# A change to a kernel

A Trainium2 kernel in raw Bass. Each change is traced through the code before it is run; then its result is given, and at the end why.

## The inputs

From the reference program:

~~~python
kernel_name = 'mk_gnn_resnorm_d1_gnn_r32_957e03'
_drawn_inputs = setup_inputs
def setup_inputs(seed: int=0):
    np.random.seed(seed)
    _w = jnp.asarray
    def _rec_inputs():
        import jax
        import jax.numpy as jnp
        _gk = jax.random.key(seed)
        x = -0.000202 + 1 * jax.random.normal(jax.random.fold_in(_gk, 1), (50000, 128), jnp.float32)
        src = jax.random.randint(jax.random.fold_in(_gk, 2), (50000,), 0, 50000, jnp.int32)
        dst = jnp.minimum((50000 * jax.random.uniform(jax.random.fold_in(_gk, 3), (50000,)) ** 2.0).astype(jnp.int32), 49999)
        _o = jnp.argsort(dst, stable=True)
        src = src[_o]
        dst = dst[_o]
        edge_weight = jax.random.uniform(jax.random.fold_in(_gk, 12), (50000,), jnp.float32, 0.0, 0.999998)
        return (x, src, dst, edge_weight)
    x, src, dst, edge_weight = _rec_inputs()
    def _L0_gnn_setup():
        import jax, jax.numpy as jnp
        import numpy as np
        N, E, H = (50000, 25000, 128)
        LN_EPS = 1e-05
        def layer_norm(x, gamma, beta):
            mu = jnp.mean(x, axis=-1, keepdims=True)
            var = jnp.mean((x - mu) ** 2, axis=-1, keepdims=True)
            return (x - mu) * jax.lax.rsqrt(var + LN_EPS) * gamma + beta
        key = jax.random.key(seed)
        ks = jax.random.split(key, 8)
        sc = 1.0 / np.sqrt(2 * H)
        return {'x': jax.random.normal(ks[0], (N, H), dtype=jnp.float32), 'edge_index': jax.random.randint(ks[1], (2, E), 0, N, dtype=jnp.int64), 'edge_weights': jax.random.uniform(ks[2], (E,), dtype=jnp.float32), 'msg_w': jax.random.normal(ks[3], (2 * H, H), dtype=jnp.float32) * sc, 'msg_b': jnp.zeros((H,), jnp.float32), 'msg_g': jnp.ones((H,), jnp.float32), 'msg_beta': jnp.zeros((H,), jnp.float32), 'upd_w': jax.random.normal(ks[4], (2 * H, H), dtype=jnp.float32) * sc, 'upd_b': jnp.zeros((H,), jnp.float32), 'upd_g': jnp.ones((H,), jnp.float32), 'upd_beta': jnp.zeros((H,), jnp.float32), 'gate_w': jax.random.normal(ks[5], (H, 1), dtype=jnp.float32) / np.sqrt(H), 'gate_b': jnp.zeros((1,), jnp.float32)}
    _L0_gnn_all = _L0_gnn_setup()
    _L0_gnn_in = {k: v for k, v in _L0_gnn_all.items() if k in ('msg_w', 'msg_b', 'msg_g', 'msg_beta', 'upd_w', 'upd_b', 'upd_g', 'upd_beta', 'gate_w', 'gate_b')}
    del _L0_gnn_all
    return {'x': x, 'src': src, 'dst': dst, 'edge_weight': edge_weight, 'L0_gnn_msg_w': _L0_gnn_in['msg_w'], 'L0_gnn_msg_b': _L0_gnn_in['msg_b'], 'L0_gnn_msg_g': _L0_gnn_in['msg_g'], 'L0_gnn_msg_beta': _L0_gnn_in['msg_beta'], 'L0_gnn_upd_w': _L0_gnn_in['upd_w'], 'L0_gnn_upd_b': _L0_gnn_in['upd_b'], 'L0_gnn_upd_g': _L0_gnn_in['upd_g'], 'L0_gnn_upd_beta': _L0_gnn_in['upd_beta'], 'L0_gnn_gate_w': _L0_gnn_in['gate_w'], 'L0_gnn_gate_b': _L0_gnn_in['gate_b']}
def setup_inputs(seed=0):
    import zlib
    import numpy as np
    out = dict(_drawn_inputs(seed))
    spreads = {'L0_gnn_msg_b': (0.0, 0.8),
     'L0_gnn_msg_g': (1.0, 0.6),
     'L0_gnn_msg_beta': (0.0, 0.8),
     'L0_gnn_upd_b': (0.0, 0.1),
     'L0_gnn_upd_g': (1.0, 0.2),
     'L0_gnn_upd_beta': (0.0, 0.297)}
    factors = {}
    for name, (base, spread) in spreads.items():
        noise = np.random.default_rng([zlib.crc32(name.encode()), seed]).standard_normal(out[name].shape)
        drawn = base * np.exp(spread * noise) if base else spread * noise
        out[name] = jnp.asarray(drawn.astype(out[name].dtype))
    for name, factor in factors.items():
        out[name] = (out[name] * factor).astype(out[name].dtype)
    return out
~~~

## The kernel

This version passes the check below. Parts that the changes do not touch are left out, as marked.

~~~python
import numpy as np
import concourse.bass as bass
from concourse import mybir
from contextlib import ExitStack
P = 128
F32 = mybir.dt.float32
BF16 = mybir.dt.bfloat16
I32 = mybir.dt.int32
ALU = mybir.AluOpType
ACT = mybir.ActivationFunctionType
AX = mybir.AxisListType
EPS = 1e-5
COUNT_EPS = 1e-8
def build(nc, x, src, dst, edge_w, msg_w, msg_b, msg_g, msg_beta, upd_w, upd_b, upd_g, upd_beta, gate_w, gate_b, out):
    N, H = x.shape
    E = src.shape[0]
    assert H == P
    BODY = 8
    PAIRS = BODY // 2
    BODIES = -(-E // (P * BODY))
    TILES = BODIES * BODY
    BE = P * BODY
    REST = E - (BODIES - 1) * BE
    LAG = 7
    ROW = H + 1
    SPACE = P * TILES
    TROWS = SPACE + BE
    assert SPACE >= N + P and 0 < REST <= BE and BE == 1024
    LATER = 1.0 / 1024
    ZC = 16
    ZROWS = TROWS // (P * ZC)
    assert ZROWS * P * ZC == TROWS
    GT = 8
    GN = GT * P
    GROUPS = -(-N // GN)
    assert GROUPS == BODIES
    UT = 2
    UNITS = PAIRS * GROUPS
    DELAY = 2 * PAIRS
    PEELED = 5
    XRING = 8
    DEPTH = 9
    table = nc.dram_tensor("table", [TROWS, ROW], F32).ap()
    ctx = ExitStack()
    with ctx:
        def sb(name, shape, dt=F32):
            return ctx.enter_context(nc.sbuf_tensor(name, shape, dt))
        def sem(name):
            return ctx.enter_context(nc.semaphore(name))
        ident = sb("ident", [P, P])
        order = sb("order", [P, P])
        ones3 = sb("ones3", [3, P], BF16)
        zeros = sb("zeros", [P, ZROWS * ROW])
        eps_c = sb("eps_c", [P, 1])
        zero_c = sb("zero_c", [P, 1])
        spare_row = sb("spare_row", [P, 1])
        msg_raw = sb("msg_raw", [P, 2, H])
        msg_wg = sb("msg_wg", [P, 2, 2 * H])
        upd_raw = sb("upd_raw", [P, 2, H])
        upd_wg = sb("upd_wg", [P, 2, 2 * H])
        reverse = sb("reverse", [BODIES, BODIES])
        gate_w_b = sb("gate_w_b", [P, H])
        gate_b_b = sb("gate_b_b", [P, 1])
        neg_mean = sb("neg_mean", [P, 6])
        gains = sb("gains", [P, 2, H])
        betas = sb("betas", [P, 2, H])
        ones_c = sb("ones_c", [P, 1])
        bias_raw = sb("bias_raw", [1, 2, H])
        bias_m = sb("bias_m", [1, 2 * H])
        bias_u = sb("bias_u", [1, 2 * H])
        part_m = sb("part_m", [1, 3, 2 * H], BF16)
        part_u = sb("part_u", [1, 3, 2 * H], BF16)
        bias3_m = sb("bias3_m", [3, 2 * H], BF16)
        bias3_u = sb("bias3_u", [3, 2 * H], BF16)
        src_raw = sb("src_raw", [BODIES, BE], I32)
        dst_raw = sb("dst_raw", [BODIES, BE], I32)
        raw3 = sb("raw3", [BODIES, 3, BE])
        bound_t = sb("bound_t", [P, TILES])
        worst = sb("worst", [P, 2])
        redo_f = sb("redo_f", [1, 1])
        redo = sb("redo", [1, 4], I32)
        src_t = sb("src_t", [P, TILES + BODY], I32)
        dst_t = sb("dst_t", [P, TILES + BODY], I32)
        w_t = sb("w_t", [P, TILES + BODY])
        key_t = sb("key_t", [P, TILES + BODY])
        above_t = sb("above_t", [P, TILES + BODY])
        dgat_t = sb("dgat_t", [P, TILES + BODY])
        src_i = sb("src_i", [P, BODY], I32)
        dst_i = sb("dst_i", [P, BODY], I32)
        key_s = sb("key_s", [P, 2, BODY])
        above_s = sb("above_s", [P, 2, BODY])
        w_s = sb("w_s", [P, 2, BODY])
        rows = sb("rows", [P, BODY, 2, H])
        xT = sb("xT", [P, 2, 4 * P])
        same = sb("same", [P, 4, P])
        dup = sb("dup", [P, BODY])
        pick = sb("pick", [P, BODY])
        scat_i = sb("scat_i", [P, BODY], I32)
        sumsq = sb("sumsq", [P, BODY])
        std = sb("std", [P, BODY])
        rstd = sb("rstd", [P, BODY])
        junk = sb("junk", [P, 2, P])
        z = sb("z", [P, 4, P])
        em = sb("em", [P, 4, P])
        stage = sb("stage", [P, BODY, ROW])
        x_early = sb("x_early", [P, 2, GT, H])
        dot_junk = sb("dot_junk", [P, GT, H])
        dots = sb("dots", [P, 2, GT])
        gates = sb("gates", [P, GROUPS * GT])
        xg = sb("xg", [P, XRING, UT, H])
        tg = sb("tg", [P, XRING, UT, ROW])
        cnt = sb("cnt", [P, 4, 3, UT])
        mg = sb("mg", [P, 4, UT, H])
        nT = sb("nT", [P, 2, 2 * UT, P])
        hg = sb("hg", [P, 4, UT, H])
        yg = sb("yg", [P, 4, UT, H])
        og = sb("og", [P, 4, UT, H])
        nsq = sb("nsq", [P, UT, H])
        ss_u = sb("ss_u", [P, 4, UT])
        std_u = sb("std_u", [P, 4, UT])
        rstd_u = sb("rstd_u", [P, 4, UT])
        gate = sb("gate", [P, 2, GT])
        keep = sb("keep", [P, 2, GT])
        stats = sb("stats", [P, 2, UT, 6])
        mv = sb("mv", [P, 4, UT, 2])
        std_o = sb("std_o", [P, 4, UT])
        rstd_o = sb("rstd_o", [P, 4, UT])
        psum = ctx.enter_context(nc.psum_tensor("psum", [P, 8, 512], F32))
        bank = [psum[:, i, :] for i in range(8)]
        XTb, Yb, Db, Ab = bank[0:4]
        XTn, Yn = bank[4:6], bank[6:8]
        loaded_idx = sem("loaded_idx")
        loaded_w = sem("loaded_w")
        filled = sem("filled")
        setup_step = sem("setup_step")
        zeroed = sem("zeroed")
        consts = sem("consts")
        setup = sem("setup")
        parts_ready = sem("parts_ready")
        bias_placed = sem("bias_placed")
        idx_staged = sem("idx_staged")
        key_staged = sem("key_staged")
        gathered = [sem(f"gathered{u}") for u in range(BODY)]
        transposed = sem("transposed")
        xT_ready = sem("xT_ready")
        y_ready = sem("y_ready")
        squared = sem("squared")
        std_ready = sem("std_ready")
        same_made = sem("same_made")
        picked = sem("picked")
        scat_ready = sem("scat_ready")
        rstd_made = sem("rstd_made")
        z_made = sem("z_made")
        em_made = sem("em_made")
        summed = sem("summed")
        staged = sem("staged")
        scattered = sem("scattered")
        raw_f = sem("raw_f")
        turned = sem("turned")
        tabled = sem("tabled")
        redo_ready = sem("redo_ready")
        redo_summed = sem("redo_summed")
        early_loaded = [sem(f"early_loaded{i}") for i in range(2)]
        padded = sem("padded")
        dots_made = sem("dots_made")
        gates_made = sem("gates_made")
        unit_loaded = [sem(f"unit_loaded{i}") for i in range(XRING)]
        cnt_step = sem("cnt_step")
        scale_ready = sem("scale_ready")
        mean_made = sem("mean_made")
        n_transposed = sem("n_transposed")
        n_xT = sem("n_xT")
        n_y = sem("n_y")
        n_squared = sem("n_squared")
        n_std = sem("n_std")
        n_rstd = sem("n_rstd")
        n_gate = sem("n_gate")
        n_z = sem("n_z")
        n_h = sem("n_h")
        n_sum = sem("n_sum")
        n_stats = sem("n_stats")
        n_mv = sem("n_mv")
        o_std = sem("o_std")
        o_rstd = sem("o_rstd")
        o_done = sem("o_done")
        stored = [sem(f"stored{i}") for i in range(4)]
        block = ctx.enter_context(nc.Block())
        def await_next(eng, sem, count, due, by):
            if isinstance(count, int):
                eng.wait_ge(sem, count)
            else:
                eng.wait_ge(sem, due)
                eng.reg_add(due, due, by)
        def bodies(eng, body, turn=None):
            for i in range(PEELED):
                body(i, i % 2)
            with eng.Fori(0, (BODIES - PEELED) // 2) as h:
                body(2 * h + PEELED, 1)
                body(2 * h + (PEELED + 1), 0)
        def tail(turn):
            for j in range(PAIRS * BODIES - DELAY, UNITS + DEPTH):
                turn(j, j % XRING)
        def once_more(eng, unit, prepare=None, finish=None):
            eng.wait_ge(redo_ready, 4)
            flag = eng.value_load(redo[0:1, 0:1])
            with eng.If(flag > 0):
                if prepare:
                    prepare()
                with eng.Fori(0, GROUPS // 2) as h:
                    for a in range(2):
                        for k in range(PAIRS):
                            s = (PAIRS * (GROUPS + a) + k) % XRING
                            unit(2 * PAIRS * h + (UNITS + PAIRS * a + k), s, 2 * h + a)
                for k in range(PAIRS):
                    unit(2 * UNITS - PAIRS + k, (2 * UNITS - PAIRS + k) % XRING, GROUPS - 1)
                if finish:
                    finish()
        def there(n):
            return not isinstance(n, int) or 0 <= n < UNITS
        def reused(n, ring):
            return not isinstance(n, int) or n >= ring
        def filled_to(n, slot, ring, by):
            return by // ring * (n - slot) + by
        def unit_rows(a, base, kk):
            return a[bass.ds(base, GN), :].rearrange("(p c h) n -> p c (h n)", c=PAIRS, h=UT)[:, kk, :]
        @block.sync
        def _(sp):
            sp.wait_ge(padded, 2)
            for t, a in ((src_raw, src), (dst_raw, dst)):
                sp.dma_start(t[0:BODIES - 1, :], a[0:E - REST].rearrange("(b e) -> b e", e=BE)).then_inc(loaded_idx, 16)
                sp.dma_start(t[BODIES - 1:BODIES, 0:REST], a[E - REST:E].rearrange("(b e) -> b e", b=1)).then_inc(loaded_idx, 16)
            sp.wait_ge(padded, 3)
            sp.dma_start(raw3[0:BODIES - 1, 2, :], edge_w[0:E - REST].rearrange("(b e) -> b e", e=BE)).then_inc(loaded_idx, 16)
            sp.dma_start(raw3[BODIES - 1:BODIES, 2, 0:REST], edge_w[E - REST:E].rearrange("(b e) -> b e", b=1)).then_inc(loaded_idx, 16)
            sp.wait_ge(filled, 1)
            zview = table.rearrange("(p c r) n -> p c (r n)", c=ZC, r=ZROWS)
            for c in range(ZC):
                sp.dma_start(zview[:, c, :], zeros[:, :]).then_inc(zeroed, 16)
            sp.wait_ge(parts_ready, 6)
            for j in range(3):
                sp.dma_start(bias3_m[j:j + 1, :], part_m[:, j, :]).then_inc(bias_placed, 16)
                sp.dma_start(bias3_u[j:j + 1, :], part_u[:, j, :]).then_inc(bias_placed, 16)
            def base_of(m):
                if isinstance(m, int):
                    return max(N - GN * (m + 1), 0)
                return sp.snap(m * -GN + (N - GN))
            def load_early(m, a, base):
                if not isinstance(m, int) or m >= 2:
                    sp.wait_ge(dots_made, GT * (m - 1))
                sp.dma_start(x_early[:, a, :, :].rearrange("p t n -> p (t n)"),
                             x[bass.ds(base, GN), :].rearrange("(p t) n -> p (t n)", t=GT)).then_inc(early_loaded[a], 16)
            def load(n, q, table_base, base, scattered_to=None):
                if reused(n, XRING):
                    used = n - 7 if isinstance(n, int) else sp.snap(n - 7)
                if q % PAIRS == 0 and scattered_to is not None:
                    sp.wait_ge(scattered, scattered_to)
                if reused(n, XRING):
                    sp.wait_ge(n_sum, used)
                sp.dma_start(tg[:, q, :, :].rearrange("p t n -> p (t n)"), unit_rows(table, table_base, q % PAIRS)).then_inc(unit_loaded[q], 16)
                sp.dma_start(xg[:, q, :, :].rearrange("p t n -> p (t n)"), unit_rows(x, base, q % PAIRS)).then_inc(unit_loaded[q], 16)
            def last_stores(n):
                for c in range(n - 4, n):
                    sp.wait_ge(stored[c % 4], filled_to(c, c % 4, 4, 16))
            def store(n, q, last, base):
                sp.wait_ge(o_done, n + 1)
                if last and q % PAIRS == 0:
                    last_stores(n)
                sp.dma_start(unit_rows(out, base, q % PAIRS),
                             og[:, q % 4, :, :].rearrange("p t n -> p (t n)")).then_inc(stored[q % 4], 16)
            def turn(j, q, i, bases):
                if there(j):
                    if q % PAIRS == 0 and not (isinstance(j, int) and j in (0, UNITS - PAIRS)):
                        sp.reg_sub(table_row, table_row, table_step)
                    last = isinstance(j, int) and j >= UNITS - PAIRS
                    load(j, q, table_last if last else sp.snap(table_row), bases[0], 16 * BODY * (i - 1))
                if there(j - 9):
                    back = 5 if q % PAIRS == 0 else 4
                    store(j - 9, (q - 9) % XRING, isinstance(i, int) and i - back == GROUPS - 1, bases[back - 3])
            load_early(0, 0, base_of(0))
            load_early(1, 1, base_of(1))
            sp.wait_ge(redo_ready, 4)
            table_row = sp.alloc_register("table_row")
            sp.reg_mov(table_row, sp.value_load(redo[0:1, 1:2], min_val=0, max_val=SPACE))
            table_step = sp.value_load(redo[0:1, 2:3], min_val=0, max_val=GN)
            table_last = sp.value_load(redo[0:1, 3:4], min_val=0, max_val=SPACE)
            def body(i, a):
                bases = base_of(i - 2), base_of(i - 4), base_of(i - 5), base_of(i + 1)
                for k in range(PAIRS):
                    turn(PAIRS * i + (k - DELAY), (PAIRS * a + k) % XRING, i, bases)
                    if k == 0 and (not isinstance(i, int) or 1 <= i < GROUPS - 1):
                        load_early(i + 1, 1 - a, bases[3])
            for i in range(PEELED):
                body(i, i % 2)
            with sp.Fori(0, (BODIES - PEELED) // 2 - 1) as h:
                body(2 * h + PEELED, 1)
                body(2 * h + (PEELED + 1), 0)
            for i in range(BODIES - 2, BODIES):
                body(i, i % 2)
            tail(lambda j, q: turn(j, q, j // PAIRS + 2, (base_of(j // PAIRS), base_of(j // PAIRS - 2), base_of(j // PAIRS - 3))))
            last_stores(UNITS)
            def unit(n, q, m):
                if q % PAIRS == 0:
                    again[0] = base_of(m)
                load(n, q, again[0], again[0])
                store(n, q, isinstance(m, int), again[0])
            again = [None]
            once_more(sp, unit, finish=lambda: last_stores(2 * UNITS))
        @block.gpsimd
        def _(pool):
            slot_used = pool.alloc_register("slot_used")
            before = pool.alloc_register("before")
            pool.reg_mov(slot_used, BODY * PEELED - BODY + 1)
            pool.reg_mov(before, 16 * (BODY * PEELED - LAG))
            nc.gpsimd.memset(src_raw[:, :], 0).then_inc(padded, 1)
            nc.gpsimd.memset(dst_raw[:, :], N + P - 1).then_inc(padded, 1)
            nc.gpsimd.memset(raw3[:, 2, :], 0.0).then_inc(padded, 1)
            nc.gpsimd.memset(reverse[:, :], 0.0).then_inc(consts, 1)
            nc.gpsimd.memset(ident[:, :], 0.0).then_inc(consts, 1)
            nc.gpsimd.memset(order[:, :], 1.0).then_inc(consts, 1)
            pool.wait_ge(consts, 3)
            nc.gpsimd.affine_select(out=reverse[:, :], in_=reverse[:, :], compare_op=ALU.not_equal, fill=1.0,
                                    base=1 - BODIES, pattern=[[1, BODIES]], channel_multiplier=1).then_inc(consts, 1)
            nc.gpsimd.affine_select(out=ident[:, :], in_=ident[:, :], compare_op=ALU.not_equal, fill=1.0,
                                    base=0, pattern=[[-1, P]], channel_multiplier=1).then_inc(consts, 1)
            nc.gpsimd.affine_select(out=order[:, :], in_=order[:, :], compare_op=ALU.is_ge, fill=LATER,
                                    base=0, pattern=[[1, P]], channel_multiplier=-1).then_inc(consts, 1)
            nc.gpsimd.iota(spare_row[:, :], pattern=[[0, 1]], base=N, channel_multiplier=1,
                           allow_small_or_imprecise_dtypes=True).then_inc(consts, 1)
            nc.gpsimd.iota(bound_t[:, :].rearrange("p (m u) -> p m u", u=BODY), pattern=[[-GN, BODIES], [0, BODY]],
                           base=N, channel_multiplier=0, allow_small_or_imprecise_dtypes=True).then_inc(consts, 1)
            def gather(i, u):
                first = isinstance(i, int) and i == 0
                if u % 4 == 0:
                    pool.wait_ge(idx_staged, 2 * i + (u // 4 + 1))
                if not first:
                    await_next(pool, transposed, BODY * i + (u - BODY + 1), slot_used, 1)
                for j, idx in ((0, src_i), (1, dst_i)):
                    nc.gpsimd.indirect_dma_start(
                        rows[:, u, j, :], None, x, bass.IndirectOffsetOnAxis(ap=idx[:, u:u + 1], axis=0)
                    ).then_inc(gathered[u], 16)
            def scatter(i, u):
                pool.wait_ge(staged, PAIRS * i + (u // 2 + 1))
                pool.wait_ge(scat_ready, 2 * (PAIRS * i + (u // 2 + 1)))
                if isinstance(i, int) and i == 0 and u == 0:
                    pool.wait_ge(zeroed, 16 * ZC)
                else:
                    await_next(pool, scattered, 16 * (BODY * i + u), before, 16)
                nc.gpsimd.indirect_dma_start(
                    table, bass.IndirectOffsetOnAxis(ap=scat_i[:, u:u + 1], axis=0), stage[:, u, :], None,
                    compute_op=ALU.add).then_inc(scattered, 16)
            def body(i, a):
                for u in range(BODY):
                    if u >= LAG:
                        scatter(i, u - LAG)
                    elif not isinstance(i, int) or i > 0:
                        scatter(i - 1, u - LAG + BODY)
                    gather(i, u)
            bodies(pool, body)
            for u in range(BODY - LAG, BODY):
                scatter(BODIES - 1, u)
        @block.tensor
        def _(pe):
            pe.wait_ge(consts, 4)
            for c, b in ((1, XTb), (0, Yb), (2, Db)):
                if c == 2:
                    pe.wait_ge(loaded_idx, 96)
                else:
                    pe.wait_ge(raw_f, 2 - c)
                for u in range(BODY):
                    last = nc.tensor.matmul(b[:, u * BODIES:(u + 1) * BODIES], raw3[:, c, u * P:(u + 1) * P],
                                            reverse[:, :], start=True, stop=True)
                last.then_inc(turned, 1)
            pe.wait_ge(setup, 1)
            nc.tensor.matmul(Ab[0:1, 2 * P:2 * P + 1], worst[:, 1:2], ones_c[:, :], start=True, stop=True).then_inc(redo_summed, 1)
            pe.wait_ge(consts, 8)
            pe.wait_ge(bias_placed, 96)
            pe.wait_ge(tabled, 3)
            def transposes(i, k, a):
                s = PAIRS * i + k
                first = isinstance(s, int) and s == 0
                if k == 0:
                    pe.wait_ge(key_staged, i + 1)
                if not first:
                    pe.wait_ge(same_made, 2 * s)
                for h in range(2):
                    u = 2 * k + h
                    nc.tensor.transpose(Db[:, h * P:(h + 1) * P], key_s[:, a, u:u + 1].broadcast_to([P, P]), ident[:, :])
                if not first:
                    pe.wait_ge(xT_ready, s)
                for h in range(2):
                    u = 2 * k + h
                    pe.wait_ge(gathered[u], 32 * i + 32)
                    for j in range(2):
                        last = nc.tensor.transpose(XTb[:, (2 * h + j) * P:(2 * h + j + 1) * P], rows[:, u, j, :], ident[:, :])
                    last.then_inc(transposed, 1)
            def products(i, k):
                s = PAIRS * i + k
                b = k % 2
                pe.wait_ge(xT_ready, s + 1)
                if not (isinstance(s, int) and s == 0):
                    pe.wait_ge(z_made, 2 * s)
                for h in range(2):
                    o = Yb[:, h * 2 * H:(h + 1) * 2 * H]
                    nc.tensor.matmul(o, ones3[:, :], bias3_m[:, :], start=True, stop=False)
                    nc.tensor.matmul(o, xT[:, b, 2 * h * P:(2 * h + 1) * P], msg_wg[:, 0, :], start=False, stop=False)
                    last = nc.tensor.matmul(o, xT[:, b, (2 * h + 1) * P:(2 * h + 2) * P], msg_wg[:, 1, :], start=False, stop=True)
                last.then_inc(y_ready, 1)
            def sums(s, b):
                pe.wait_ge(em_made, 2 * s + 2)
                if not isinstance(s, int) or s >= 1:
                    pe.wait_ge(staged, s)
                for h in range(2):
                    q = 2 * b + h
                    last = nc.tensor.matmul(Ab[:, h * P:(h + 1) * P], same[:, q, :], em[:, q, :], start=True, stop=True)
                last.then_inc(summed, 1)
            def unit_transposes(n, q):
                pe.wait_ge(unit_loaded[q], filled_to(n, q, XRING, 32))
                pe.wait_ge(mean_made, n + 1)
                if reused(n, 2):
                    pe.wait_ge(n_xT, n - 1)
                for t in range(UT):
                    nc.tensor.transpose(XTn[q % 2][:, 2 * t * P:(2 * t + 1) * P], xg[:, q, t, :], ident[:, :])
                    last = nc.tensor.transpose(XTn[q % 2][:, (2 * t + 1) * P:(2 * t + 2) * P], mg[:, q % 4, t, :], ident[:, :])
                last.then_inc(n_transposed, 1)
            def unit_products(n, q):
                pe.wait_ge(n_xT, n + 1)
                if reused(n, 2):
                    pe.wait_ge(n_z, n - 1)
                for t in range(UT):
                    o = Yn[q % 2][:, t * 2 * H:(t + 1) * 2 * H]
                    nc.tensor.matmul(o, ones3[:, :], bias3_u[:, :], start=True, stop=False)
                    nc.tensor.matmul(o, nT[:, q % 2, 2 * t, :], upd_wg[:, 0, :], start=False, stop=False)
                    last = nc.tensor.matmul(o, nT[:, q % 2, 2 * t + 1, :], upd_wg[:, 1, :], start=False, stop=True)
                last.then_inc(n_y, 1)
            def body(i, a):
                for k in range(PAIRS):
                    n = PAIRS * i + (k - DELAY - 3)
                    q = (PAIRS * a + k - 3) % XRING
                    transposes(i, k, a)
                    if there(n):
                        unit_transposes(n, q)
                    if not (isinstance(i, int) and i == 0 and k == 0):
                        sums(PAIRS * i + (k - 1), (k - 1) % 2)
                    products(i, k)
                    if there(n):
                        unit_products(n, q)
            bodies(pe, body)
            sums(PAIRS * BODIES - 1, 1)
            def unit(n, q, m=None):
                unit_transposes(n, q)
                unit_products(n, q)
            def turn(j, q):
                if there(j - 3):
                    unit(j - 3, (q - 3) % XRING)
            tail(turn)
            once_more(pe, unit)
        @block.scalar
        def _(act):
            act.dma_start(msg_raw[:, :, :], msg_w.rearrange("(a p) n -> p a n", p=P)).then_inc(loaded_w, 16)
            act.dma_start(upd_raw[:, :, :], upd_w.rearrange("(a p) n -> p a n", p=P)).then_inc(loaded_w, 16)
            act.dma_start(gate_w_b[:, :], gate_w.rearrange("n a -> a n").broadcast_to([P, H])).then_inc(loaded_w, 16)
            for j, (g, b) in enumerate(((msg_g, msg_beta), (upd_g, upd_beta))):
                act.dma_start(gains[:, j, :], g.rearrange("(a n) -> a n", a=1).broadcast_to([P, H])).then_inc(loaded_w, 16)
                act.dma_start(betas[:, j, :], b.rearrange("(a n) -> a n", a=1).broadcast_to([P, H])).then_inc(loaded_w, 16)
            act.dma_start(bias_raw[:, 0, :], msg_b.rearrange("(a n) -> a n", a=1)).then_inc(loaded_w, 16)
            act.dma_start(bias_raw[:, 1, :], upd_b.rearrange("(a n) -> a n", a=1)).then_inc(loaded_w, 16)
            act.dma_start(gate_b_b[:, :], gate_b.rearrange("(a n) -> a n", a=1).broadcast_to([P, 1])).then_inc(loaded_w, 16)
            act.wait_ge(setup, 1)
            def evacuate(i, k):
                s = PAIRS * i + k
                act.wait_ge(transposed, 2 * s + 2)
                if not isinstance(s, int) or s >= 2:
                    act.wait_ge(y_ready, s - 1)
                nc.scalar.activation(xT[:, k % 2, :], XTb[:, :], ACT.Copy).then_inc(xT_ready, 1)
            def variances(i, k):
                s = PAIRS * i + k
                act.wait_ge(y_ready, s + 1)
                if not isinstance(s, int) or s >= 1:
                    act.wait_ge(squared, 2 * s)
                for h in range(2):
                    u = 2 * k + h
                    nc.scalar.activation(junk[:, h, :], Yb[:, h * 2 * H:h * 2 * H + H], ACT.Square,
                                         accum_out=sumsq[:, u:u + 1]).then_inc(squared, 1)
                act.wait_ge(squared, 2 * s + 2)
                nc.scalar.activation(std[:, 2 * k:2 * k + 2], sumsq[:, 2 * k:2 * k + 2], ACT.Sqrt, bias=eps_c[:, :],
                                     scale=1.0 / H).then_inc(std_ready, 1)
            def sums(s, k):
                act.wait_ge(summed, s + 1)
                if not isinstance(s, int) or s >= PAIRS:
                    act.wait_ge(scattered, 32 * s + 16 * (2 - BODY))
                nc.scalar.activation(stage[:, 2 * k:2 * k + 2, 0:H], Ab[:, 0:2 * P].rearrange("p (h n) -> p h n", h=2),
                                     ACT.Copy).then_inc(staged, 1)
            def make_gates(m, a):
                act.wait_ge(dots_made, GT * m + GT)
                nc.scalar.activation(gates[:, bass.ds(GT * m, GT)], dots[:, a, :], ACT.Sigmoid,
                                     bias=gate_b_b[:, :]).then_inc(gates_made, 1)
            def evacuate_unit(n, q):
                act.wait_ge(n_transposed, n + 1)
                if reused(n, 2):
                    act.wait_ge(n_y, n - 1)
                nc.scalar.activation(nT[:, q % 2, :, :].rearrange("p t n -> p (t n)"), XTn[q % 2][:, :], ACT.Copy).then_inc(n_xT, 1)
            def variances_unit(n, q):
                act.wait_ge(n_y, n + 1)
                if reused(n, 4):
                    act.wait_ge(n_std, n - 3)
                if reused(n, 1):
                    act.wait_ge(n_squared, UT * n)
                for t in range(UT):
                    nc.scalar.activation(nsq[:, t, :], Yn[q % 2][:, 2 * t * H:2 * t * H + H], ACT.Square,
                                         accum_out=ss_u[:, q % 4, t:t + 1]).then_inc(n_squared, 1)
                act.wait_ge(n_squared, UT * n + UT)
                if reused(n, 4):
                    act.wait_ge(n_rstd, n - 3)
                nc.scalar.activation(std_u[:, q % 4, :], ss_u[:, q % 4, :], ACT.Sqrt, scale=1.0 / H, bias=eps_c[:, :]).then_inc(n_std, 1)
            def gated(n, q, m):
                act.wait_ge(n_z, n + 1)
                act.wait_ge(n_gate, 2 * m + 2)
                for t in range(UT):
                    c = UT * (q % PAIRS) + t
                    last = nc.scalar.activation(hg[:, q % 4, t, :], hg[:, q % 4, t, :], ACT.Relu,
                                                scale=gate[:, q // PAIRS, c:c + 1])
                last.then_inc(n_h, 1)
            def std_out(n, q):
                act.wait_ge(n_mv, n + 1)
                if reused(n, 4):
                    act.wait_ge(o_rstd, n - 3)
                nc.scalar.activation(std_o[:, q % 4, :], mv[:, q % 4, :, 1], ACT.Sqrt, bias=eps_c[:, :]).then_inc(o_std, 1)
            def body(i, a):
                for k in range(PAIRS):
                    j = PAIRS * i + (k - DELAY)
                    q = PAIRS * a + k
                    evacuate(i, k)
                    if there(j - 5):
                        gated(j - 5, (q - 5) % XRING, i - 4 if k == 0 else i - 3)
                    if k == 1 and not (isinstance(i, int) and i == 0):
                        make_gates(i - 1, 1 - a)
                    if there(j - 3):
                        evacuate_unit(j - 3, (q - 3) % XRING)
                    if not (isinstance(i, int) and i == 0 and k == 0):
                        sums(PAIRS * i + (k - 1), (k - 1) % PAIRS)
                    variances(i, k)
                    if there(j - 7):
                        std_out(j - 7, (q - 7) % XRING)
                    if there(j - 3):
                        variances_unit(j - 3, (q - 3) % XRING)
            bodies(act, body)
            sums(PAIRS * BODIES - 1, PAIRS - 1)
            make_gates(GROUPS - 1, (GROUPS - 1) % 2)
            def turn(j, q):
                if there(j - 5):
                    gated(j - 5, (q - 5) % XRING, (j - 5) // PAIRS)
                if there(j - 7):
                    std_out(j - 7, (q - 7) % XRING)
                if there(j - 3):
                    evacuate_unit(j - 3, (q - 3) % XRING)
                    variances_unit(j - 3, (q - 3) % XRING)
            tail(turn)
            def unit(n, q, m):
                evacuate_unit(n, q)
                variances_unit(n, q)
                gated(n, q, m + GROUPS)
                std_out(n, q)
            once_more(act, unit)
        @block.vector
        def _(dve):
            stats_made = dve.alloc_register("stats_made")
            dve.reg_mov(stats_made, PAIRS * PEELED - DELAY - 6 + 1)
            done = [0]
            step = setup_step
            def link(ins):
                done[0] += 1
                ins.then_inc(step, 1)
                dve.wait_ge(step, done[0])
            nc.vector.memset(zeros[:, :], 0.0).then_inc(filled, 1)
            link(nc.vector.memset(ones3[:, :], 1.0))
            link(nc.vector.memset(ones_c[:, :], 1.0))
            link(nc.vector.memset(eps_c[:, :], EPS))
            dve.wait_ge(loaded_idx, 96)
            nc.vector.tensor_copy(raw3[:, 1, :], dst_raw[:, :]).then_inc(raw_f, 1)
            nc.vector.tensor_copy(raw3[:, 0, :], src_raw[:, :]).then_inc(raw_f, 1)
            dve.wait_ge(consts, 8)
            def tiles_in_order(b):
                return b[:, 0:TILES].rearrange("p (u m) -> p m u", u=BODY)
            def whole(t):
                return t[:, 0:TILES].rearrange("p (m u) -> p m u", u=BODY)
            for t in (dgat_t, src_t, key_t, w_t, above_t):
                link(nc.vector.memset(t[:, TILES:], 0))
            dve.wait_ge(turned, 1)
            nc.vector.tensor_copy(whole(key_t), tiles_in_order(XTb)).then_inc(tabled, 1)
            dve.wait_ge(tabled, 1)
            link(nc.vector.tensor_scalar(dgat_t[:, 0:TILES], key_t[:, 0:TILES], float(N - 1), None, ALU.min))
            dve.wait_ge(turned, 2)
            nc.vector.tensor_copy(whole(src_t), tiles_in_order(Yb)).then_inc(tabled, 1)
            dve.wait_ge(tabled, 2)
            def stage_idx(i, h):
                lo = BODY * i + 4 * h
                nc.vector.tensor_copy(src_i[:, 4 * h:4 * h + 4], src_t[:, bass.ds(lo, 4)])
                nc.vector.tensor_copy(dst_i[:, 4 * h:4 * h + 4], dgat_t[:, bass.ds(lo, 4)]).then_inc(idx_staged, 1)
            stage_idx(0, 0)
            stage_idx(0, 1)
            dve.wait_ge(turned, 3)
            nc.vector.tensor_copy(whole(w_t), tiles_in_order(Db)).then_inc(tabled, 1)
            link(nc.vector.tensor_scalar(above_t[:, 0:TILES], key_t[:, 0:TILES], spare_row[:, :], None, ALU.subtract))
            link(nc.vector.tensor_tensor(bound_t[:, :], dgat_t[:, 0:TILES], bound_t[:, :], ALU.subtract))
            link(nc.vector.tensor_reduce(worst[:, 0:1], bound_t[:, :], AX.X, ALU.max))
            link(nc.vector.tensor_scalar(worst[:, 1:2], worst[:, 0:1], 0.0, None, ALU.is_ge))
            dve.wait_ge(loaded_w, 16 * 10)
            for j, (raw, cen) in enumerate(((msg_raw, msg_wg), (upd_raw, upd_wg))):
                for a in range(2):
                    c = 2 * j + a
                    link(nc.vector.tensor_reduce(neg_mean[:, c:c + 1], raw[:, a, :], AX.X, ALU.add))
                    link(nc.vector.tensor_scalar(neg_mean[:, c:c + 1], neg_mean[:, c:c + 1], -1.0 / H, None, ALU.mult))
                    link(nc.vector.tensor_scalar(cen[:, a, 0:H], raw[:, a, :], neg_mean[:, c:c + 1], None, ALU.add))
                    link(nc.vector.tensor_tensor(cen[:, a, H:2 * H], cen[:, a, 0:H], gains[:, j, :], ALU.mult))
            for j, row in enumerate((bias_m, bias_u)):
# ... lines 616 to 620 left out
            made = 0
            for row, parts in ((bias_m, part_m), (bias_u, part_u)):
                for j in range(3):
                    made = made + 1
                    nc.vector.tensor_copy(parts[:, j, :], row[:, :]).then_inc(parts_ready, 1)
                    dve.wait_ge(parts_ready, made)
                    link(nc.vector.tensor_tensor(row[:, :], row[:, :], parts[:, j, :], ALU.subtract))
            nc.vector.memset(zero_c[:, :], 0.0).then_inc(setup, 1)
# ... lines 629 to 646 left out
            def mean(n, q):
                dve.wait_ge(scale_ready, n + 1)
                if reused(n, 4):
                    dve.wait_ge(n_transposed, n - 3)
                for t in range(UT):
                    last = nc.vector.tensor_scalar(mg[:, q % 4, t, :], tg[:, q, t, 0:H], cnt[:, q % 4, 2, t:t + 1], None, ALU.mult)
                last.then_inc(mean_made, 1)
            def group_gates(m, a, again):
                if again or not isinstance(m, int) or m >= 2:
                    dve.wait_ge(n_sum, PAIRS * (m - 1) + (UNITS if again else 0))
                if not again:
                    dve.wait_ge(gates_made, m + 1)
                these = gates[:, bass.ds(GT * m, GT)]
                nc.vector.tensor_copy(gate[:, a, :], these).then_inc(n_gate, 1)
                nc.vector.tensor_scalar(keep[:, a, :], these, -1.0, 2.0, ALU.mult, ALU.add).then_inc(n_gate, 1)
            def root_update(n, q):
                dve.wait_ge(n_std, n + 1)
                if reused(n, 4):
                    dve.wait_ge(n_z, n - 3)
                nc.vector.reciprocal(rstd_u[:, q % 4, :], std_u[:, q % 4, :]).then_inc(n_rstd, 1)
            def norm_update(n, q):
                dve.wait_ge(n_rstd, n + 1)
                if reused(n, 4):
                    dve.wait_ge(n_sum, n - 3)
                for t in range(UT):
                    last = nc.vector.scalar_tensor_tensor(
                        hg[:, q % 4, t, :], Yn[q % 2][:, (2 * t + 1) * H:(2 * t + 2) * H], rstd_u[:, q % 4, t:t + 1],
                        betas[:, 1, :], ALU.mult, ALU.add)
                last.then_inc(n_z, 1)
            def residual(n, q, m):
                dve.wait_ge(n_h, n + 1)
                dve.wait_ge(n_gate, 2 * m + 2)
                if reused(n, 4):
                    dve.wait_ge(o_done, n - 3)
                for t in range(UT):
                    c = UT * (q % PAIRS) + t
                    last = nc.vector.scalar_tensor_tensor(
                        yg[:, q % 4, t, :], xg[:, q, t, :], keep[:, q // PAIRS, c:c + 1], hg[:, q % 4, t, :], ALU.mult, ALU.add)
                last.then_inc(n_sum, 1)
            def moments(n, q):
                if reused(n, 2):
                    dve.wait_ge(n_mv, n - 1)
                dve.wait_ge(n_sum, n + 1)
                for t in range(UT):
                    last = nc.vector.bn_stats(stats[:, q % 2, t, :], yg[:, q % 4, t, :])
                last.then_inc(n_stats, 1)
            def aggregate(n, q):
                if reused(n, 4):
                    dve.wait_ge(o_done, n - 3)
                await_next(dve, n_stats, n + 1, stats_made, 1)
                for t in range(UT):
                    last = nc.vector.bn_aggr(mv[:, q % 4, t, :], stats[:, q % 2, t, :])
                last.then_inc(n_mv, 1)
            def root_out(n, q):
                dve.wait_ge(o_std, n + 1)
                if reused(n, 4):
                    dve.wait_ge(o_done, n - 3)
                nc.vector.reciprocal(rstd_o[:, q % 4, :], std_o[:, q % 4, :]).then_inc(o_rstd, 1)
            def norm_out(n, q):
                dve.wait_ge(o_rstd, n + 1)
                if reused(n, 4):
                    dve.wait_ge(stored[q % 4], filled_to(n - 4, q % 4, 4, 16))
                for t in range(UT):
                    last = nc.vector.tensor_scalar(og[:, q % 4, t, :], yg[:, q % 4, t, :], mv[:, q % 4, t, 0:1],
                                                   rstd_o[:, q % 4, t:t + 1], ALU.subtract, ALU.mult)
                last.then_inc(o_done, 1)
            def gate_dots(m, a, k):
                if k == 0:
                    dve.wait_ge(early_loaded[a], filled_to(m, a, 2, 16))
                    if not isinstance(m, int) or m >= 2:
                        dve.wait_ge(gates_made, m - 1)
                    if not isinstance(m, int) or m >= 1:
                        dve.wait_ge(dots_made, GT * m)
                for t in (2 * k, 2 * k + 1):
                    nc.vector.scalar_tensor_tensor(dot_junk[:, t, :], x_early[:, a, t, :], 1.0, gate_w_b[:, :], ALU.mult, ALU.mult,
                                                   accum_out=dots[:, a, t:t + 1]).then_inc(dots_made, 1)
            def stage_keys(i, a):
                if not isinstance(i, int) or i >= 2:
                    dve.wait_ge(em_made, BODY * (i - 1))
                    dve.wait_ge(scat_ready, BODY * (i - 1))
                lo = BODY * i
                nc.vector.tensor_copy(above_s[:, a, :], above_t[:, bass.ds(lo, BODY)])
                nc.vector.tensor_copy(w_s[:, a, :], w_t[:, bass.ds(lo, BODY)])
                nc.vector.tensor_copy(key_s[:, a, :], key_t[:, bass.ds(lo, BODY)]).then_inc(key_staged, 1)
# ... lines 731 to 830 left out
_INS = ["x", "src", "dst", "edge_weight", "L0_gnn_msg_w", "L0_gnn_msg_b", "L0_gnn_msg_g", "L0_gnn_msg_beta",
        "L0_gnn_upd_w", "L0_gnn_upd_b", "L0_gnn_upd_g", "L0_gnn_upd_beta", "L0_gnn_gate_w", "L0_gnn_gate_b"]
def kernel(**inputs):
# ... lines 834 to 839 left out
    for name in _INS:
        a = _np.ascontiguousarray(inputs[name])
        arrays[f"in_{name}_dram"] = a
        args.append(nc.dram_tensor(f"in_{name}_dram", a.shape, _mybir.dt.from_np(a.dtype), kind="ExternalInput").ap())
    args.append(nc.dram_tensor("out_0_dram", inputs["x"].shape, _mybir.dt.float32, kind="ExternalOutput").ap())
# ... lines 845 to 848 left out
~~~

## The check

Each version is built for the chip and then run in the instruction-level simulator with its race detector on. The run must end, and the outputs must be finite and agree with the reference within bounds. A version can fail by a data race, a semaphore race, a deadlock, NaN or inf, wrong values, a read of memory that it has not written, or a refusal by the build. The simulator fills memory that was never written with NaN and refuses most reads of bytes that still belong to an earlier tile.

## Change 1, to the kernel above

~~~diff
--- before.py
+++ after.py
@@ -21,7 +21,7 @@
     TILES = BODIES * BODY
     BE = P * BODY
     REST = E - (BODIES - 1) * BE
-    LAG = 7
+    LAG = 6
     ROW = H + 1
     SPACE = P * TILES
     TROWS = SPACE + BE
@@ -133,7 +133,6 @@
         loaded_w = sem("loaded_w")
         filled = sem("filled")
         setup_step = sem("setup_step")
-        zeroed = sem("zeroed")
         consts = sem("consts")
         setup = sem("setup")
         parts_ready = sem("parts_ready")
@@ -155,6 +154,7 @@
         summed = sem("summed")
         staged = sem("staged")
         scattered = sem("scattered")
+        zeroed = [sem(f"zeroed{i}") for i in range(2)]
         raw_f = sem("raw_f")
         turned = sem("turned")
         tabled = sem("tabled")
@@ -225,6 +225,13 @@
             return a[bass.ds(base, GN), :].rearrange("(p c h) n -> p c (h n)", c=PAIRS, h=UT)[:, kk, :]
         @block.sync
         def _(sp):
+            zview = table.rearrange("(p c r) n -> p c (r n)", c=ZC, r=ZROWS)
+            def zero(c):
+                if c >= 2:
+                    sp.wait_ge(zeroed[c % 2], 16 * (c // 2))
+                sp.dma_start(zview[:, c, :], zeros[:, :]).then_inc(zeroed[c % 2], 16)
+            sp.wait_ge(filled, 1)
+            zero(0)
             sp.wait_ge(padded, 2)
             for t, a in ((src_raw, src), (dst_raw, dst)):
                 sp.dma_start(t[0:BODIES - 1, :], a[0:E - REST].rearrange("(b e) -> b e", e=BE)).then_inc(loaded_idx, 16)
@@ -232,14 +239,6 @@
             sp.wait_ge(padded, 3)
             sp.dma_start(raw3[0:BODIES - 1, 2, :], edge_w[0:E - REST].rearrange("(b e) -> b e", e=BE)).then_inc(loaded_idx, 16)
             sp.dma_start(raw3[BODIES - 1:BODIES, 2, 0:REST], edge_w[E - REST:E].rearrange("(b e) -> b e", b=1)).then_inc(loaded_idx, 16)
-            sp.wait_ge(filled, 1)
-            zview = table.rearrange("(p c r) n -> p c (r n)", c=ZC, r=ZROWS)
-            for c in range(ZC):
-                sp.dma_start(zview[:, c, :], zeros[:, :]).then_inc(zeroed, 16)
-            sp.wait_ge(parts_ready, 6)
-            for j in range(3):
-                sp.dma_start(bias3_m[j:j + 1, :], part_m[:, j, :]).then_inc(bias_placed, 16)
-                sp.dma_start(bias3_u[j:j + 1, :], part_u[:, j, :]).then_inc(bias_placed, 16)
             def base_of(m):
                 if isinstance(m, int):
                     return max(N - GN * (m + 1), 0)
@@ -277,6 +276,8 @@
                     back = 5 if q % PAIRS == 0 else 4
                     store(j - 9, (q - 9) % XRING, isinstance(i, int) and i - back == GROUPS - 1, bases[back - 3])
             load_early(0, 0, base_of(0))
+            for c in range(1, ZC):
+                zero(c)
             load_early(1, 1, base_of(1))
             sp.wait_ge(redo_ready, 4)
             table_row = sp.alloc_register("table_row")
@@ -342,7 +343,8 @@
                 pool.wait_ge(staged, PAIRS * i + (u // 2 + 1))
                 pool.wait_ge(scat_ready, 2 * (PAIRS * i + (u // 2 + 1)))
                 if isinstance(i, int) and i == 0 and u == 0:
-                    pool.wait_ge(zeroed, 16 * ZC)
+                    for z in zeroed:
+                        pool.wait_ge(z, 16 * ZC // 2)
                 else:
                     await_next(pool, scattered, 16 * (BODY * i + u), before, 16)
                 nc.gpsimd.indirect_dma_start(
@@ -465,6 +467,10 @@
             act.dma_start(bias_raw[:, 0, :], msg_b.rearrange("(a n) -> a n", a=1)).then_inc(loaded_w, 16)
             act.dma_start(bias_raw[:, 1, :], upd_b.rearrange("(a n) -> a n", a=1)).then_inc(loaded_w, 16)
             act.dma_start(gate_b_b[:, :], gate_b.rearrange("(a n) -> a n", a=1).broadcast_to([P, 1])).then_inc(loaded_w, 16)
+            act.wait_ge(parts_ready, 6)
+            for j in range(3):
+                act.dma_start(bias3_m[j:j + 1, :], part_m[:, j, :]).then_inc(bias_placed, 16)
+                act.dma_start(bias3_u[j:j + 1, :], part_u[:, j, :]).then_inc(bias_placed, 16)
             act.wait_ge(setup, 1)
             def evacuate(i, k):
                 s = PAIRS * i + k
~~~

### Trace

1. The diff, in order.
   - `LAG = 7` becomes `LAG = 6`. Printed uses are `before`'s start value, pool's `body`, and the range of scatters after `bodies`.
   - The single `zeroed` becomes a list of two, created after `scattered`.
   - sync: `zview` and a helper `zero(c)` move to the top. `filled` is awaited and `zero(0)` issued before the index loads.
   - sync: the old 16-DMA zero loop and the six bias DMAs with their `parts_ready` wait are removed.
   - sync: `zero(1)` to `zero(15)` sit between `load_early(0, ...)` and `load_early(1, ...)`.
   - gpsimd: the first scatter waits for both semaphores at `16 * ZC // 2`.
   - scalar: `parts_ready` wait and the six bias DMAs follow the weight loads and precede `act.wait_ge(setup, 1)`.

2. Constants. E = 50000 and BE = 1024 give BODIES = 49, TILES = 392, SPACE = 50176 and TROWS = 51200. ZROWS = 51200 / 2048 = 25. The view has 16 chunks. Each takes 25 × 129 elements per partition, the width of `zeros`. Chunks c = 0 to 15 are issued once each: `zero(0)` and `range(1, ZC)`. The whole table is still covered.

3. Do the zero semaphores count right? Even c uses `zeroed[0]` and odd c uses `zeroed[1]`, eight DMAs each, final value 128. For c = 2 the wait is `zeroed[0] >= 16`, after c = 0 alone. For c = 3 it is `zeroed[1] >= 16`. For c = 8 it is `zeroed[0] >= 64`, after c = 0, 2, 4, 6. For c = 15 it is `zeroed[1] >= 112`, after seven. So each semaphore has at most one DMA in flight, and every value waited for is the sum of all its DMAs issued so far. The Trainium skill's DMA page warns that two DMAs in flight on one semaphore can fill each other's count; here that cannot occur. Pool's wait for 16 × 16 // 2 = 128 on each is the full sum. No ambiguous wait.

4. Is `zeros` written before `zero(0)`? `sp.wait_ge(filled, 1)` precedes it, and `filled` is incremented by the DVE's `memset(zeros...)`, printed as its first engine instruction, with no wait before it. Sync therefore cannot be held there by a cycle, and the index loads follow. Those still wait `padded` 2 and 3, pool's first memsets. `loaded_idx` still receives six increments of 16, i.e. 96, as both PE and DVE wait.

5. Can sync stall in `zero(1..15)` for ever? Each wait is met by sync's own earlier DMA, already issued. `load_early(0)` precedes them, so `early_loaded[0]` is not held behind them. `load_early(1)` comes after, without a wait inside because m = 1 < 2. Nothing in the zero chain needs another engine after `filled`. It ends.

6. Is the table ordered for all users? The first scatter waits both 128s. Each later scatter waits the preceding `scattered`, so it follows by the chain. Sync's table loads wait `scattered >= 16 * BODY * (i - 1)`: at i = 2 this is 128, tiles 0 to 7, which is behind the zeros. The zeros' DRAM writes are ordered with every printed access.

7. Bias DMAs on scalar. `parts_ready` reaches 6 from the six DVE copies into `part_m` and `part_u`. These need `loaded_w >= 160`: two weights, the gate, four gains and betas, two biases and the gate bias are ten DMAs, all issued on scalar before its new wait. They also need `turned` 3, from PE, which waits only `consts`, `loaded_idx` and `raw_f` there. No scalar compute appears among the printed predecessors. The lines after `for j, row in enumerate((bias_m, bias_u))` are left out; that block previously also had to finish before `setup`, which scalar awaited before any compute, so the new earlier wait adds no scalar work to the cycle. `setup` is incremented after the parts. Closed: no deadlock.

8. Data of the bias DMAs. Sources are complete at `parts_ready` 6, as each copy increments it. The following subtracts read `parts` and write `row`, so they do not disturb the source. Destinations are rows 0 to 2 of `bias3_m` and `bias3_u`, the same bf16 type, legal for an HWDGE plain copy from ACT. PE waits `bias_placed >= 96` = 6 × 16. Sync had a `parts_ready` wait which also ordered its later work. Those later sync DMAs write `x_early`, `tg`, `xg` and `out`, none of them touched by setup in printed lines, so losing it exposes nothing printed.

9. LAG = 6, pool's trips. Body 0: u = 0 to 5 gather only. At u = 6 scatter(0,0) precedes gather 6, and at u = 7 scatter(0,1) precedes gather 7. Body 1: u = 0 to 5 gives scatter(0, u + 2), tiles 2 to 7; then u = 6, 7 give tiles 8, 9. The last body 48 emits its slots 0 and 1, and `range(2, 8)` emits slots 2 to 7. Every tile is scattered once and in order.

10. Register `before`. It starts at 16 × (40 − 6) = 544. The first loop scatter is at i = 5, u = 0: scatter(4, 2), tile 34, which needs 16 × 34 = 544. For `scatter(i - 1, ...)` in the loop, i is symbolic, so the register branch is taken and 16 is added each time. Peeled body 4 ends at scatter(4, 1), tile 33 with an immediate 528. The loop's 44 bodies hold 352 scatters, tiles 34 to 385, and the tail starts at scatter(48, 2) = tile 386 with an immediate. Agreement. `slot_used` = 33 matches 8 × 5 − 8 + 1 and does not depend on LAG.

11. Does the shorter lag make a cycle? Scatter t is now ahead of gather t + 6. Tile 0 needs `staged >= 1`, with gathers 0 to 5 issued, pairs 0 to 2. PE's `sums(0)` follows transposes of pair 1, tiles 2 and 3. Scalar's `sums(0)` follows `evacuate(0,1)`, also pair 1. With the old lag, tile 0 had gathers 0 to 6, still only pairs 0 to 2 complete; PE's half pair 3 yields `transposed` 7, and the printed scalar waits are for even counts. Tile 1 needs the same pair 0 and tile 0's completion.

12. Middle trip: tile 2 (pair 1) is ahead of gather 8, with pairs 0 to 3 complete. Formerly gather 8 was also out, half of pair 4. Generally scatter 2p has pairs through p + 2 available in both. Gather 8 also awaits `idx_staged >= 3`. DVE's body order and the waits around `stage_idx(i, h)` inside it are left out. If they are by pairs or by halves of four tiles, as the names and the half staging suggest, the available set is unchanged; an odd-tile wait could not be excluded from the print.

13. Reuse of `stage`. Scalar at s = 4 waits `scattered >= 128 − 96 = 32`, tiles 0 and 1, which pool now issues no later in its order than before. The formula follows the ring of eight, not LAG. Gather slot reuse still waits `transposed`. DVE's rewriting of `scat_i` and of `stage`'s last column is left out and stays unjudged.

14. Names and limits. `for z in zeroed` makes a local `z` inside pool's `scatter`, which does not use the tensor `z`. `zero` and `zview` are defined before use. One semaphore is added to fewer than a hundred, against the 256 on the core, of which some are reserved. No SBUF growth.

15. Forecast. No printed access loses its ordering, counts agree at both ends of the register handover, and the zero chain waits on sync's own DMAs. The riskiest new access is the first accumulate into `table` against the split zeroing, closed by `pool.wait_ge(z, 16 * ZC // 2)` on both. The remaining risk is the unprinted DVE body against the shorter lag. A pass is expected.

Verdict before the run: it passes the check (chance of passing: 90 in 100).

### Result

The version passed the check.

## Why change 1 passed

A near version failed with a semaphore race:

~~~text
SemaphoreRace: SP (I-65) waits for semaphore $104 zeroed >= 16, which can be met by SP (I-53) (incremented it to 16) and also by SP (I-63) (incremented it to 32): on hardware the wait may pass after either.
~~~

From that version to this one:

~~~diff
--- before.py
+++ after.py
@@ -134,5 +134,4 @@
         filled = sem("filled")
         setup_step = sem("setup_step")
-        zeroed = sem("zeroed")
         consts = sem("consts")
         setup = sem("setup")
@@ -156,4 +155,5 @@
         staged = sem("staged")
         scattered = sem("scattered")
+        zeroed = [sem(f"zeroed{i}") for i in range(2)]
         raw_f = sem("raw_f")
         turned = sem("turned")
@@ -229,6 +229,6 @@
             def zero(c):
                 if c >= 2:
-                    sp.wait_ge(zeroed, 16 * (c - 1))
-                sp.dma_start(zview[:, c, :], zeros[:, :]).then_inc(zeroed, 16)
+                    sp.wait_ge(zeroed[c % 2], 16 * (c // 2))
+                sp.dma_start(zview[:, c, :], zeros[:, :]).then_inc(zeroed[c % 2], 16)
             sp.wait_ge(filled, 1)
             zero(0)
@@ -344,5 +344,6 @@
                 pool.wait_ge(scat_ready, 2 * (PAIRS * i + (u // 2 + 1)))
                 if isinstance(i, int) and i == 0 and u == 0:
-                    pool.wait_ge(zeroed, 16 * ZC)
+                    for z in zeroed:
+                        pool.wait_ge(z, 16 * ZC // 2)
                 else:
                     await_next(pool, scattered, 16 * (BODY * i + u), before, 16)
~~~

The easiest place to break was the throttle that spaces the table-zeroing DMAs. In the near version, `zero(2)` waits `zeroed >= 16 * (2 - 1)`, which is 16, while `zero(0)` and `zero(1)` have both been issued on one semaphore and neither is known to be complete. The message says just this: the wait for 16 can be met by I-53 (to 16) or by I-63 (to 32), likely the DMAs of `zero(0)` and `zero(1)`.

The passing version uses `zeroed[c % 2]`. `zero(2)` waits `zeroed[0] >= 16`, and only `zero(0)` has incremented that semaphore. At c = 15 the wait is `zeroed[1] >= 112`, the sum of its seven earlier DMAs. Each semaphore therefore has one DMA in flight, and two may still overlap.

The deciding rule comes from the message and agrees with the Trainium skill's DMA page: engines finish independently, so a count below the sum of all DMAs in flight on a semaphore, with their increments not ordered one after another, does not say which one landed. Pool's first scatter waits 16 * 16 // 2 = 128 on each, the full total.

The handover for `LAG = 6` also holds: `before` starts at 16 * (40 - 6) = 544, exactly the 34 scatters before tile 34.

On a chip. No chip run of this version is shown, and a pass in the simulator leaves that open.

The trace in hindsight. The forecast was right, and step 3 decided it: one DMA in flight per semaphore, with every wait at the full sum issued so far. The near version's message confirms that this was the real hazard. Recounting gives 16 chunks, waits of 64 at c = 8 and 112 at c = 15, and 352 loop scatters covering tiles 34 to 385. Steps 12 and 13 rested on the left-out DVE body, and step 12 guessed its waits from names; step 7 also passed over left-out lines. The pass settles these doubts for the simulator: no deadlock with the shorter lag or the moved bias DMAs, and no race on `scat_i` or the last column of `stage`.

To carry over. When DMAs are throttled by waiting for an earlier one, check at each wait that the value equals the sum of all DMAs on that semaphore whose increments are ordered neither after the wait nor after the increments it counts. To keep two in flight, alternate two semaphores and make the final consumer wait for the full total of each.
